# A change to a kernel

A Trainium2 kernel in raw Bass. Each change is traced through the code before it is run; then its result is given, and at the end why.

## The inputs

From the reference program:

~~~python
kernel_name = 'mk_cond_seq_d4_seqx_r4_11be6b'
~~~

The reference program's inputs, by name, type and shape:

~~~text
x: float32 [16, 256, 288]
cond_1152: float32 [16, 288]
L0_cond_P: float32 [288, 64]
L0_cond_W: float32 [2016, 288]
L0_cond_b: float32 [2016]
L1_cond_W_qkv: float32 [288, 864]
L1_cond_b_qkv: float32 [864]
L1_cond_W_proj: float32 [288, 288]
L1_cond_b_proj: float32 [288]
L1_cond_W_fc1: float32 [288, 1152]
L1_cond_b_fc1: float32 [1152]
L1_cond_W_fc2: float32 [1152, 288]
L1_cond_b_fc2: float32 [288]
L1_cond_W_ada: float32 [288, 1728]
L1_cond_b_ada: float32 [1728]
L2_cond_qkv_w: float32 [288, 864]
L2_cond_qkv_b: float32 [864]
L2_cond_out_w: float32 [288, 288]
L2_cond_out_b: float32 [288]
L2_cond_w1: float32 [288, 1152]
L2_cond_b1: float32 [1152]
L2_cond_w2: float32 [1152, 288]
L2_cond_b2: float32 [288]
L2_cond_ada_w: float32 [288, 1728]
L2_cond_ada_b: float32 [1728]
L3_cond_w_qkv: float32 [288, 864]
L3_cond_b_qkv: float32 [864]
L3_cond_w_proj: float32 [288, 288]
L3_cond_b_proj: float32 [288]
L3_cond_w_fc1: float32 [288, 1152]
L3_cond_b_fc1: float32 [1152]
L3_cond_w_fc2: float32 [1152, 288]
L3_cond_b_fc2: float32 [288]
L3_cond_w_ada: float32 [288, 1728]
L3_cond_b_ada: float32 [1728]
~~~

## The kernel

This version passes the check below. Parts that the changes do not touch are left out, as marked.

~~~python
from contextlib import ExitStack
import concourse.bass as bass
from concourse import mybir
F32 = mybir.dt.float32
F32R = mybir.dt.float32r
ALU = mybir.AluOpType
ACT = mybir.ActivationFunctionType
AX = mybir.AxisListType
P = 128
B, T, C = 16, 256, 288
R = 64
L = 3
H = 16
HD = C // H
KC, NCH = 96, 3
FF = 4 * C
# ... lines 17 to 24 stand in the diff
QK_USES, UP_USES = 3, 5
SCALE = float(HD) ** -0.5
def rotation_setup(nc, dram, keep):
    mods, u_twice, g_rot = keep["mods"], keep["u_twice"], keep["g_rot"]
    ident = keep["ident"]
    with ExitStack() as ctx:
        def sb(name, shape, dt=F32):
            return ctx.enter_context(nc.sbuf_tensor(name, shape, dt))
        def sem(name):
# ... lines 34 to 40 stand in the diff
        a_raw = sb("a_rows", [P, NPAIR, R])
        skew_mask = sb("skew_mask", [P, R])
# ... lines 43 to 53 left out
        ones = sb("ones", [R, P])
# ... lines 55 to 67 left out
        ps_a = ctx.enter_context(nc.psum_tensor("ps_a", [P, 2, 512], F32))
        ps_b = ctx.enter_context(nc.psum_tensor("ps_b", [P, 2, 512], F32))
        ada_ps = ctx.enter_context(nc.psum_tensor("ada_ps", [P, 2, 512], F32))
# ... lines 71 to 78 left out
        s_ada_out = sem("s_ada_out")
# ... lines 80 to 107 left out
        def elimination(engine, step, square=None):
# ... lines 109 to 164 left out
        def _(pe):
            mm = nc.tensor.matmul
            pe.wait_ge(s_p, 32)
            for c in range(NCH):
                last = mm(ps_a[0:R, 0, 0:R], p_nat[:, c, :], p_nat[:, c, :], start=c == 0, stop=c == NCH - 1)
# ... lines 170 to 179 left out
            def square(r, n):
                pe.wait_ge(s_sq, 2 * NPAIR * r + 2 * n + 14)
                bank = ps_a[:, n % 2, :]
                mm(bank[:, 0:P], f_mat[:, n, :], e_mat[:, n, :], start=True, stop=True)
                mm(bank[:, P:2 * P], e_mat[:, n, :], f_mat[:, n, :], start=True, stop=True).then_inc(s_sq_ps, 1)
# ... lines 185 to 187 left out
            for n in range(8):
# ... lines 189 to 191 left out
                for c in range(NCH):
                    k = KC + (c == NCH - 1)
                    last = mm(ps_b[0:B, n % 2, :], silu_c[0:k, c, :],
                              w_rot[0:k, c, n * 512:(n + 1) * 512], start=c == 0, stop=c == NCH - 1)
                last.then_inc(s_rot_ps, 1)
            def modulation(l, outputs):
# ... lines 198 to 213 stand in the diff
                                  start=c == 0, stop=c == NCH - 1)
                last.then_inc(s_ada_ps, 1)
            modulation(0, range(12))
            gate_rows(0)
            def product(out, lhs, rhs):
                for n in range(NPAIR):
                    last = mm(out[:, n // 4, (n % 4) * P:(n % 4 + 1) * P], lhs[:, n, :], rhs[:, n, :],
                              start=True, stop=True)
                last.then_inc(s_exp_ps, 1)
# ... lines 223 to 242 left out
            for c in range(NCH):
                last = mm(ps_a[0:KC, 0, c * R:(c + 1) * R], p_t[:, c * KC:(c + 1) * KC], c_t[:, 0, :],
# ... lines 245 to 253 left out
        def _(dve):
# ... lines 255 to 267 left out
            def step(j, parity, square, pairs):
# ... lines 269 to 294 left out
                V.reciprocal(c[6], c[5]).then_inc(s_top, 1)
                dve.wait_ge(s_top, 7 * j + 4)
                V.scalar_tensor_tensor(out=c[4], in0=c[2], scalar=beta, in1=top[:, bass.ds(j, 1)],
                                       op0=ALU.mult, op1=ALU.add).then_inc(s_top, 1)
                beside()
                dve.wait_ge(s_top, 7 * j + 6)
                V.tensor_scalar(c[7], c[4], c[6], lower[:, 0, bass.ds(j, 1)], ALU.mult, ALU.mult).then_inc(s_top, 1)
                dve.wait_ge(s_top, 7 * j + 7)
                V.scalar_tensor_tensor(out=top[:, :], in0=t[:, 0:R], scalar=c[7], in1=top[:, :],
                                       op0=ALU.mult, op1=ALU.add).then_inc(s_top, 1)
            def square(r, n):
                dve.wait_ge(s_sq_ps, NPAIR * r + n + 1)
                for m, part in ((e_mat, slice(0, P)), (f_mat, slice(P, 2 * P))):
                    V.scalar_tensor_tensor(out=m[:, n, :], in0=m[:, n, :], scalar=2.0, in1=ps_a[:, n % 2, part],
                                           op0=ALU.mult, op1=ALU.add).then_inc(s_sq, 1)
            steps = elimination(dve, step, square)
# ... lines 311 to 320 stand in the diff
            dve.wait_ge(s_a_ld, 32)
            dve.wait_ge(s_chain, 1)
            for half in range(2):
                h = slice(half * R, (half + 1) * R)
                V.tensor_tensor(a_pos[h, :, h], a_raw[h, :, :],
                                skew_mask[h, :].unsqueeze(1).to_broadcast([R, NPAIR, R]),
                                ALU.mult).then_inc(s_chain, 1)
            dve.wait_ge(s_chain, 3)
            V.tensor_scalar(a_neg[:, :, :], a_pos[:, :, :], -1.0, None, ALU.mult).then_inc(s_exp_sb, 1)
# ... lines 330 to 335 left out
            V.tensor_copy(a_sq[:, :, :], blocks(ps_a)).then_inc(s_exp_sb, 1)
# ... lines 337 to 378 left out
def apply_rotation(nc, dram, keep):
    ident, u_twice, g_rot = keep["ident"], keep["u_twice"], keep["g_rot"]
    with ExitStack() as ctx:
        def sb(name, shape, dt=F32):
            return ctx.enter_context(nc.sbuf_tensor(name, shape, dt))
        def sem(name):
            return ctx.enter_context(nc.semaphore(name))
# ... lines 386 to 391 left out
        xt_ps = [ctx.enter_context(nc.psum_tensor(f"xt_ps{i}", [P, 2, 512], F32)) for i in range(2)]
        z_ps = ctx.enter_context(nc.psum_tensor("z_ps", [P, 2, 512], F32))
# ... lines 394 to 489 left out
        def _(dve):
# ... lines 491 to 494 left out
            def step(m, k):
                i = AHEAD * m + k
                if k % 2 == 0 and follows(m, k, 2):
                    nc.vector.tensor_copy(g_now[:, (k // 2 + 1) % 2, :].unsqueeze(1),
                                          g_rot[:, bass.ds(2 * m + k // 2 + 1, 1), :]).then_inc(s_g, 1)
                for t in range(2):
# ... lines 501 to 503 left out
                    nc.vector.tensor_tensor(x_out[:, k % 2, t, :], d_ps[:, t, 0:C], x_in[:, k, t, :],
                                            ALU.add).then_inc(s_out, 1)
            batches(dve, step)
def layers(nc, dram, keep):
    ident, mods = keep["ident"], keep["mods"]
    with ExitStack() as ctx:
        def sb(name, shape, dt=F32):
# ... lines 511 to 524 stand in the diff
        x_out = sb("x_out", [P, 2, C])
        gated = sb("gated", [P, 2, C])
        gate_a = sb("gate_a", [P, C])
        gate_f = sb("gate_f", [P, C])
        stats = sb("stats", [P, 2, 6])
# ... lines 530 to 539 stand in the diff
        v_sb = sb("v_sb", [P, 2, H, 32])
        maxima = sb("maxima", [P, 2, 2, H // 2])
        neg_max = sb("neg_max", [H, T], F32R)
        probs = sb("probs", [P, 3, 2, 2, T])
# ... lines 544 to 548 left out
        scores = [ctx.enter_context(nc.psum_tensor(f"scores{i}", [P, 2, 2, T], F32)) for i in range(2)]
        pv_ps = ctx.enter_context(nc.psum_tensor("pv_ps", [P, 512], F32))
        sum_ps = ctx.enter_context(nc.psum_tensor("sum_ps", [P, 512], F32))
        att_ps = ctx.enter_context(nc.psum_tensor("att_ps", [P, 512], F32))
        mlp_ps = ctx.enter_context(nc.psum_tensor("mlp_ps", [P, 512], F32))
        qk_bank = (att_ps, mlp_ps, att_ps)
        token_bank = (mlp_ps, sum_ps)
        up_bank = (mlp_ps, sum_ps)
        spread_bank = (sum_ps, pv_ps)
        s_init = sem("s_init")
# ... lines 559 to 561 left out
        s_stage = [sem("s_stage0"), sem("s_stage1")]
        s_w_high = sem("s_w_high")
        s_w_low = sem("s_w_low")
# ... lines 565 to 572 left out
        s_xhat_a = sem("s_xhat_a")
        s_xhat_m = sem("s_xhat_m")
# ... lines 575 to 578 left out
        s_hhi_a = sem("s_hhi_a")
        s_hhi_m = sem("s_hhi_m")
        s_hlo_a = sem("s_hlo_a")
        s_hlo_m = sem("s_hlo_m")
# ... lines 583 to 587 left out
        s_v_ps = sem("s_v_ps")
# ... lines 589 to 612 left out
        s_x_st = sem("s_x_st")
        s_tick = [sem("s_tick_sp"), sem("s_tick_pool"), sem("s_tick_dve")]
# ... lines 615 to 632 stand in the diff
            with engine.Fori(0, L - 1) as l:
                half_step(l, 1)
# ... lines 635 to 652 left out
        def _(sp):
            def hold(semaphore, value):
                sp.wait_ge(semaphore, value)
                sp.sem_inc(s_tick[0], 1)
# ... lines 657 to 660 left out
            sp.dma_start(sel[:, :], dram["sel"]).then_inc(s_sel, 16)
            sp.dma_start(x_in[:, :, :], dram["out"][0]).then_inc(s_xin, 16)
            qk_rows = dram["qk_scratch"].rearrange("s a b c d t -> s (a b c d) t")
# ... lines 664 to 670 stand in the diff
                for i, made in enumerate((s_qk_hi, s_qk_lo)):
                    hold(made, 3 * it + 3)
                    if i == 0:
                        hold(s_stack, 192 * it + 16)
# ... lines 675 to 720 left out
            sp.wait_ge(s_x_st, 16 * B * (L + 1))
        @block.gpsimd
        def _(pool):
            tt = nc.gpsimd.tensor_tensor
# ... lines 725 to 730 left out
            def inverse_deviation(order, it):
                pool.wait_ge(s_var[order], 2 * it + 2)
                pool.sem_inc(s_tick[1], 1)
                nc.gpsimd.tensor_scalar(rstd[:, 0, :], mean_var[:, :, 1], EPS, None, ALU.add).then_inc(s_pow[order], 1)
                pool.wait_ge(s_pow[order], it + 1)
                tt(rstd[:, 1, :], rstd[:, 0, :], minus_half[:, :], ALU.pow).then_inc(s_rstd[order], 1)
# ... lines 737 to 761 stand in the diff
                low_weights("w_in", 0)
                inverse_deviation(0, 0)
                attention_low(0)
                inverse_deviation(0, 1)
                low_weights("w_out", 0)
                attention_low(1)
            def half_step(l, b):
                it = l * B + b
                before, after, after_next = neighbours(l, b)
# ... lines 771 to 790 left out
                if at(b, 0) and before:
                    low_weights("w_out", l)
                if before:
                    add_mlp(it - 1)
            def add_attention(it):
                pool.wait_ge(s_xmid, 16 * it + 16)
                for t in range(2):
# ... lines 798 to 805 stand in the diff
                    width = (tiles.stop - tiles.start) * T
                    pool.wait_ge(s_gelu, 2 * (UP_USES * it + n + 1))
                    low(hidden[1][:, tiles, :].rearrange("p a t -> p (a t)"), g_full[:, n % 2, 0:width],
                        hidden[0][:, tiles, :].rearrange("p a t -> p (a t)"), s_g_lo)
            def add_mlp(it):
                for t in range(2):
# ... lines 812 to 814 left out
                    tt(x_out[:, t, :], x_one[:, t, :], gated[:, t, :], ALU.add).then_inc(s_x_out, 1)
# ... lines 816 to 824 left out
        def _(act):
            act.sem_inc(s_exp, PRE_EXP)
            act.sem_inc(s_neg, PRE)
# ... lines 828 to 853 stand in the diff
                if n == 0:
                    act.wait_ge(s_qk_st, 64 * it + 16)
                tiles = slice(2 * n, min(2 * n + 2, QK_TILES))
                rows = QK_ROWS if tiles.stop < QK_TILES else 2 * C - QK_ROWS * (QK_TILES - 1)
                width = (tiles.stop - tiles.start) * T
                evict(qk[0][0:rows, tiles, :].rearrange("p a t -> p (a t)"), qk_bank[n][0:rows, 0:width], ACT.Copy)\
                    .then_inc(s_qk_hi, 1)
            def v_evict(it, kt):
                act.wait_ge(s_v_ps, 2 * it + kt + 1 + PRE)
# ... lines 863 to 882 left out
            def gelu(it, n):
# ... lines 884 to 888 left out
                width = (tiles.stop - tiles.start) * T
                bank = up_bank[n % 2]
# ... lines 891 to 902 left out
            def half_step(l, b):
                it = l * B + b
                before, after, after_next = neighbours(l, b)
                negate_maxima(it)
                for n in range(3):
# ... lines 908 to 911 left out
                    if n == 1 and at(b, 1):
                        high_weights("w_up", l, (0, 1))
                for u in range(2, 5):
                    exponentials(it, u)
                    if at(b, 1):
# ... lines 917 to 922 stand in the diff
                    high_weights("w_up", l, (5,))
# ... lines 924 to 952 left out
        def _(pe):
            mm = nc.tensor.matmul
# ... lines 955 to 957 left out
            for sm in (s_v_ps, s_up, s_max_ps, s_proj):
# ... lines 959 to 965 stand in the diff
                    a, c = s
                    for left, w in ((high, 0), (high, 1), (low_part, 0)):
# ... lines 968 to 984 stand in the diff
                else:
                    pe.wait_ge(s_h_a, NCH * it + 2)
# ... lines 987 to 993 stand in the diff
                        pe.wait_ge(s_proj_gated, 2 * it + 2 + PRE)
# ... lines 995 to 997 left out
                    transposes(it, mlp_ps, (2,), s_tr_m)
# ... lines 999 to 1004 stand in the diff
                    if m_between:
# ... lines 1006 to 1008 left out
                else:
# ... lines 1010 to 1031 stand in the diff
                if u < 2:
                    pe.wait_ge(s_exp, 8 * it - 1 + u + PRE_EXP)
                else:
                    pe.wait_ge(s_max, 8 * it + u - 1)
                for par in range(2):
                    r = slice(R * par, R * par + 3 * HD)
                    for qt in range(2):
                        last = mm(scores[u % 2][:, par, qt, :], q_stack[r, u, qt * P:(qt + 1) * P],
                                  k_stack[r, u, :], start=True, stop=True)
                last.then_inc(s_score, 1)
            def maxima_transposes(it, after):
                pe.wait_ge(s_max, 8 * it + 8)
                pe.wait_ge(s_h_a, NCH * (it + 2 if after else it + 1))
                pe.wait_ge(s_v, 2 * it + 2 + PRE)
                for qt in range(2):
                    last = nc.tensor.transpose(att_ps[0:H, qt * P:(qt + 1) * P],
                                               maxima[:, qt, :, :].rearrange("p a b -> p (a b)"), ident[:, :])
                last.then_inc(s_max_ps, 1)
            def shifted_unit(it, u):
# ... lines 1051 to 1054 left out
                for par in range(2):
                    r = slice(R * par, R * par + 3 * HD + 1)
                    for kt in range(2):
                        last = mm(scores[u % 2][:, par, kt, :], k_stack[r, u, kt * P:(kt + 1) * P],
                                  q_stack[r, u, :], start=True, stop=True)
                last.then_inc(s_st, 1)
            def weighted_values(it, g):
# ... lines 1062 to 1068 left out
                for kt in range(2):
                    for i in range(4):
                        u = 2 * g + i // 2
                        last = mm(pv_ps[32 * i:32 * i + 32, (g % 2) * T:(g % 2 + 1) * T], v_sb[:, kt, 4 * g + i, :],
                                  probs[:, u % 3, i % 2, kt, :], start=kt == 0, stop=kt == 1, tile_position=(0, 32 * i))
                last.then_inc(s_pv, 1)
            def spread_sums(it, half):
# ... lines 1076 to 1078 left out
                mm(spread_bank[half][:, :], sel[:, :], o_full[:, half, :], start=True, stop=True).then_inc(s_sum, 1)
            def projection(it, t):
# ... lines 1081 to 1083 left out
                split(token_bank[t][:, 0:C], o_att[0], o_att[1], w_out,
                      [(lambda o, g=g: o[:, g // 2, (g % 2) * T + t * P:(g % 2) * T + (t + 1) * P],
                        lambda w, g=g: w[:, g, :]) for g in range(NG)]).then_inc(s_proj, 1)
# ... lines 1087 to 1113 stand in the diff
                             [(lambda h, m=m: h[:, m, t * P:(t + 1) * P], lambda w, m=m: w[:, m, :]) for m in tiles],
                             start=False, stop=part == 1)
                if part == 1:
                    last.then_inc(s_down, 1)
            def weights_ready(name, l):
                pe.wait_ge(s_w_low, NP * l + OF[name].stop)
# ... lines 1120 to 1131 left out
            def half_step(l, b):
                it = l * B + b
                before, after, after_next = neighbours(l, b)
# ... lines 1135 to 1203 left out
            def epilogue():
# ... lines 1205 to 1209 left out
                for n in range(UP_USES):
                    up(it, n)
                for t in range(2):
                    down(it, t, 0)
                    down(it, t, 1)
            whole_run(pe, prologue, half_step, epilogue)
# ... lines 1216 to 1226 stand in the diff
                dve.sem_inc(sm, PRE)
            dve.sem_inc(s_down_gated, PRE2)
            def norm(order, it, x_tile, ready, done):
                for t in range(2):
                    if ready:
                        ready(t)
                    nc.vector.bn_stats(out=stats[:, t, :], in_=x_tile[:, t, :]).then_inc(s_stats[order], 1)
                for t in range(2):
                    dve.wait_ge(s_stats[order], 2 * it + t + 1)
                    dve.sem_inc(s_tick[2], 1)
                    nc.vector.bn_aggr(out=mean_var[:, t, :], in_=stats[:, t, :]).then_inc(s_var[order], 1)
            def x_hats(order, it, x_tile, done):
# ... lines 1239 to 1255 stand in the diff
                rows = QK_ROWS if tiles.stop < QK_TILES else 2 * C - QK_ROWS * (QK_TILES - 1)
                width = (tiles.stop - tiles.start) * T
                tt(qk[1][0:rows, tiles, :].rearrange("p a t -> p (a t)"), qk_bank[n][0:rows, 0:width],
                   qk[0][0:rows, tiles, :].rearrange("p a t -> p (a t)").bitcast(F32), ALU.subtract)\
# ... lines 1260 to 1269 left out
            def normalise(it, half):
                dve.wait_ge(s_inv, 2 * it + half + 1 + PRE)
                tt(o_full[:, half, :], o_full[:, half, :], inv_sum[:, half, :], ALU.mult).then_inc(s_o, 1)
# ... lines 1273 to 1275 left out
            def gate_projection(it):
                dve.wait_ge(s_gate_a, 16 * it + 16)
                for t in range(2):
                    dve.wait_ge(s_proj, 2 * it + t + 1 + PRE)
                    dve.wait_ge(s_x_out, 2 * it - 1 + t + PRE2)
                    tt(gated[:, t, :], token_bank[t][:, 0:C], gate_a[:, :], ALU.mult).then_inc(s_proj_gated, 1)
            def mlp_norm(it):
                norm(1, it, x_one, lambda t: dve.wait_ge(s_x_one, 2 * it + t + 1 + PRE), s_xhat_m)
# ... lines 1284 to 1290 stand in the diff
                dve.wait_ge(s_down, 2 * it + t + 1 + PRE)
                tt(gated[:, t, :], token_bank[t][:, 0:C], gate_f[:, :], ALU.mult).then_inc(s_down_gated, 1)
            def prologue():
                attention_norm(0)
                x_hats(0, 0, x_in, s_xhat_a)
# ... lines 1296 to 1304 left out
            def half_step(l, b):
                it = l * B + b
                before, after, after_next = neighbours(l, b)
# ... lines 1308 to 1349 left out
def _in_chunks(np, weight, bias):
    n = weight.shape[1]
    out = np.zeros((KC + 1, NCH, n), weight.dtype)
# ... lines 1353 to 1358 stand in the diff
        for i in range(4):
            out[32 * i:32 * i + HD, g] = weight[(4 * g + i) * HD:(4 * g + i + 1) * HD]
    out[HD, 0] = bias
    return out
_LAYERS = [
    dict(qkv=("L1_cond_W_qkv", "L1_cond_b_qkv"), out=("L1_cond_W_proj", "L1_cond_b_proj"),
         up=("L1_cond_W_fc1", "L1_cond_b_fc1"), down=("L1_cond_W_fc2", "L1_cond_b_fc2"),
         ada=("L1_cond_W_ada", "L1_cond_b_ada")),
    dict(qkv=("L2_cond_qkv_w", "L2_cond_qkv_b"), out=("L2_cond_out_w", "L2_cond_out_b"),
         up=("L2_cond_w1", "L2_cond_b1"), down=("L2_cond_w2", "L2_cond_b2"),
         ada=("L2_cond_ada_w", "L2_cond_ada_b")),
    dict(qkv=("L3_cond_w_qkv", "L3_cond_b_qkv"), out=("L3_cond_w_proj", "L3_cond_b_proj"),
         up=("L3_cond_w_fc1", "L3_cond_b_fc1"), down=("L3_cond_w_fc2", "L3_cond_b_fc2"),
         ada=("L3_cond_w_ada", "L3_cond_b_ada")),
]
def _layout(np, inputs):
    a = {k: np.asarray(v) for k, v in inputs.items()}
    f = np.float32
    upper = np.triu_indices(R, k=1)
    index = np.zeros((R, R), np.int64)
    index[upper] = np.arange(len(upper[0]))
    index = index + index.T
    signs = (np.triu(np.ones((R, R)), 1) - np.tril(np.ones((R, R)), -1)) * 2.0 ** -SQUARINGS
# ... lines 1382 to 1387 stand in the diff
        "cond_t": a["cond_1152"].T.reshape(NCH, KC, B).transpose(1, 0, 2),
# ... lines 1389 to 1400 stand in the diff
        "sel": selector,
    }
def build(nc, dram):
    dram["v_scratch"] = nc.dram_tensor("v_scratch", (B, R * R), F32, kind="Internal").ap()
    dram["gate_scratch"] = nc.dram_tensor("gate_scratch", (L, B, 2 * C), F32, kind="Internal").ap()
    dram["qk_scratch"] = nc.dram_tensor("qk_scratch", (2, 2, H // 2, 2, HD, T), F32, kind="Internal").ap()
# ... lines 1407 to 1413 stand in the diff
            rotation_setup(nc, dram, keep)
            apply_rotation(nc, dram, keep)
        layers(nc, dram, keep)
def kernel(**inputs):
# ... lines 1418 to 1422 left out
    arrays, dram = {}, {}
    for name, a in _layout(_np, inputs).items():
        arrays[f"in_{name}"] = _np.ascontiguousarray(a)
        dram[name] = nc.dram_tensor(f"in_{name}", a.shape, _mybir.dt.from_np(a.dtype), kind="ExternalInput").ap()
    dram["out"] = nc.dram_tensor("out_x", (B, P, 2, C), F32, kind="ExternalOutput").ap()
# ... lines 1428 to 1431 left out
~~~

## The check

Each version is built for the chip and then run in the instruction-level simulator with its race detector on. The run must end, and the outputs must be finite and agree with the reference within bounds. A version can fail by a data race, a semaphore race, a deadlock, NaN or inf, wrong values, a read of memory that it has not written, or a refusal by the build. The simulator fills memory that was never written with NaN and refuses most reads of bytes that still belong to an earlier tile. The race detector takes semaphore waits and drains, with what follows from them, as order. Queue order serves between TensorE's matmuls and transposes, except in the row-tile case below; on another engine it does not order a compute instruction's write after an earlier compute instruction's read, whatever the distance. It also counts as data races, when nothing orders them, two engines on one PSUM bank and 32-partition quadrant, reads included; two matmuls from different row tiles of one tiling mode into one bank and quadrant; and two Pool instructions in which different Q7 cores both read or both write the same 16 partitions, the cores being counted from each operand's start partition. A wait on an engine's compute instruction covers its earlier compute instructions. Most reads of SBUF or PSUM bytes last written under another tensor's name are refused, padding included.

## Change 1, to the kernel above

~~~diff
--- before.py
+++ after.py
@@ -17,8 +17,12 @@
 NPAIR = B // 2
 SQUARINGS = 8
 EPS = 1e-6
-MOD_COLUMNS = [k * C + c * KC for k in (0, 3, 1, 4) for c in range(NCH)]
-GATE_COLUMNS = [2 * C, 5 * C]
+MOD_KINDS = (0, 3, 1, 4)
+STACK = KC + 2
+STACK_LOW = slice(R, KC + 1)
+MOD_WIDTH = 2 * P + KC
+GATE_START = 4 * MOD_WIDTH
+ADA = GATE_START + 2 * C
 NG = H // 4
 NF = FF // P
 QK_ROWS, QK_TILES = 7 * HD, 5
@@ -34,7 +38,7 @@
             return ctx.enter_context(nc.semaphore(name))
         cond = sb("cond", [KC, NCH, B])
         silu_c = sb("silu_c", [KC + 1, NCH, B])
-        w_ada = sb("w_ada", [KC + 1, L, NCH, 6 * C])
+        w_ada = sb("w_ada", [KC + 1, L, NCH, ADA])
         gates = sb("gates", [B, L, 2 * C])
         w_rot = sb("w_rot", [KC + 1, NCH, R * R])
         v_rot = sb("v_rot", [B, R * R])
@@ -198,16 +202,17 @@
                 if 0 in outputs:
                     pe.wait_ge(s_wada[l], 16)
                     if l:
-                        pe.wait_ge(s_ada_out, 2 * l)
+                        pe.wait_ge(s_ada_out, 8 * l)
                         pe.wait_ge(s_gates, 2 * l)
                 for n in outputs:
-                    src = MOD_COLUMNS[n]
+                    src, width = n // 3 * MOD_WIDTH + n % 3 * P, (P, P, KC)[n % 3]
                     for c in range(NCH):
                         k = KC + (c == NCH - 1)
-                        mm(ada_ps[0:KC, 0, n * B:(n + 1) * B], w_ada[0:k, l, c, src:src + KC],
+                        mm(ada_ps[0:width, 0, n * B:(n + 1) * B], w_ada[0:k, l, c, src:src + width],
                            silu_c[0:k, c, :], start=c == 0, stop=c == NCH - 1)
             def gate_rows(l):
-                for n, src in enumerate(GATE_COLUMNS):
+                for n in range(2):
+                    src = GATE_START + n * C
                     for c in range(NCH):
                         k = KC + (c == NCH - 1)
                         last = mm(ada_ps[0:B, n, 192:192 + C], silu_c[0:k, c, :], w_ada[0:k, l, c, src:src + C],
@@ -311,10 +316,14 @@
             next(steps)
             def modulation_out(l):
                 dve.wait_ge(s_ada_ps, l + 1)
-                mp = ada_ps[0:KC, 0, 0:12 * B].rearrange("p (n b) -> p n b", b=B)
-                V.tensor_copy(mods[:, 0:6, l * B:(l + 1) * B], mp[:, 0:6, :]).then_inc(s_ada_out, 1)
-                V.tensor_scalar(mods[:, 6:12, l * B:(l + 1) * B], mp[:, 6:12, :], 1.0, None,
-                                ALU.add).then_inc(s_ada_out, 1)
+                out = ada_ps[:, 0, 0:12 * B].rearrange("p (k c b) -> p k c b", c=3, b=B)
+                here = slice(l * B, (l + 1) * B)
+                for rows, c in ((slice(0, P), slice(0, 2)), (slice(0, KC), slice(2, 3))):
+                    for k in range(2):
+                        V.tensor_copy(mods[rows, k, c, here], out[rows, k, c, :]).then_inc(s_ada_out, 1)
+                    for k in range(2, 4):
+                        V.tensor_scalar(mods[rows, k, c, here], out[rows, k, c, :], 1.0, None,
+                                        ALU.add).then_inc(s_ada_out, 1)
                 for n in range(2):
                     V.tensor_copy(gates[:, l, n * C:(n + 1) * C], ada_ps[0:B, n, 192:192 + C]).then_inc(s_gates, 1)
             modulation_out(0)
@@ -511,14 +520,14 @@
             return ctx.enter_context(nc.sbuf_tensor(name, shape, dt))
         def sem(name):
             return ctx.enter_context(nc.semaphore(name))
-        w_in = [sb(f"w_in{i}", [KC + 1, NCH, 3 * C], F32R) for i in range(2)]
+        w_in = [sb(f"w_in{i}", [P, 3 - i, 3 * C], F32R) for i in range(2)]
         w_out = [sb(f"w_out{i}", [P, NG, C], F32R) for i in range(2)]
-        w_up = [sb(f"w_up{i}", [KC + 1, NCH, FF], F32R) for i in range(2)]
+        w_up = [sb(f"w_up{i}", [P, 3 - i, FF], F32R) for i in range(2)]
         w_down = [sb(f"w_down{i}", [P, NF, C], F32R) for i in range(2)]
-        b_down = [sb(f"b_down{i}", [1, C], F32R) for i in range(2)]
+        b_down = sb("b_down", [R // 2 + 1, C], F32R)
         staging = sb("staging", [P, 2, 3 * C])
         sel = sb("sel", [P, P])
-        one_row = sb("one_row", [1, P], F32R)
+        ones = sb("ones_l", [R // 2 + 1, P], F32R)
         x_in = sb("x_in", [P, 2, C])
         x_mid = sb("x_mid", [P, 2, C])
         x_one = sb("x_one", [P, 2, C])
@@ -530,10 +539,10 @@
         mean_var = sb("mean_var", [P, 2, 2])
         rstd = sb("rstd", [P, 2, 2])
         minus_half = sb("minus_half", [P, 2])
-        x_hat = sb("x_hat", [P, 2, C])
-        h_full = sb("h_full", [KC, NCH, T])
-        h_att = [sb(f"h_att{i}", [KC + 1, NCH, T], F32R) for i in range(2)]
-        h_mlp = [sb(f"h_mlp{i}", [KC + 1, NCH, T], F32R) for i in range(2)]
+        x_hat = sb("x_hat", [P, 2, MOD_WIDTH])
+        h_full = sb("h_full", [P, 3, T])
+        h_att = [sb(f"h_att{i}", [P, 3 - i, T], F32R) for i in range(2)]
+        h_mlp = [sb(f"h_mlp{i}", [P, 3 - i, T], F32R) for i in range(2)]
         qk = [sb(f"qk{i}", [QK_ROWS, QK_TILES, T], F32R) for i in range(2)]
         q_stack = sb("q_stack", [P, H // 2, T], F32R)
         k_stack = sb("k_stack", [P, H // 2, T], F32R)
@@ -615,18 +624,28 @@
         block = ctx.enter_context(nc.Block())
         PRE_EXP, PRE_PV, G_PRE, PRE2, PRE = 2, 2, 2, 2, 1
         TRS = 2
-        pieces = [(w_in, (slice(0, KC + 1), c, slice(0, 3 * C)), "w_in", KC + 1, 3 * C) for c in range(NCH)]
-        pieces += [(w_out, (slice(0, P), slice(2 * n, 2 * n + 2), slice(0, C)), "w_out", P, 2 * C) for n in range(2)]
-        pieces += [(w_up, (slice(0, KC + 1), c, slice(n * 576, (n + 1) * 576)), "w_up", KC + 1, 576)
-                   for c in range(NCH) for n in range(2)]
-        pieces += [(w_down, (slice(0, P), slice(3 * n, 3 * n + 3), slice(0, C)), "w_down", P, 3 * C) for n in range(3)]
-        pieces += [(b_down, (slice(0, 1), slice(0, C)), "b_down", 1, C)]
+        def piece(name, high, low, low_rows, view, rows, cols):
+            return dict(name=name, high=high, low=low, low_rows=low_rows, view=view, rows=rows, cols=cols)
+        def chunks(name, pair, c, cols):
+            if c < 2:
+                return piece(name, pair[0][:, c, cols], pair[1][:, c, cols], slice(0, P), (slice(0, P), c, cols), P,
+                             cols.stop - cols.start)
+            stack = pair[0][0:STACK, 2, cols]
+            return piece(name, stack, stack, STACK_LOW, (slice(0, STACK), 2, cols), STACK, cols.stop - cols.start)
+        def groups(name, pair, n, size):
+            g = slice(size * n, size * n + size)
+            return piece(name, pair[0][:, g, :], pair[1][:, g, :], slice(0, P), (slice(0, P), g, slice(0, C)), P, size * C)
+        pieces = [chunks("w_in", w_in, c, slice(0, 3 * C)) for c in range(NCH)]
+        pieces += [groups("w_out", w_out, n, 2) for n in range(2)]
+        pieces += [chunks("w_up", w_up, c, slice(n * 576, n * 576 + 576)) for c in range(NCH) for n in range(2)]
+        pieces += [groups("w_down", w_down, n, 3) for n in range(3)]
+        pieces += [piece("b_down", b_down[:, :], b_down[:, :], slice(R // 2, R // 2 + 1), None, R // 2 + 1, C)]
         NP = len(pieces)
         OF = {name: range(a, b) for name, a, b in (("w_in", 0, 3), ("w_out", 3, 5), ("w_up", 5, 11), ("w_down", 11, 15))}
-        def staged(n, view):
-            _, _, _, rows, cols = pieces[n]
-            part = staging[0:rows, n % 2, 0:cols]
-            return part.rearrange("p (a c) -> p a c", c=C) if len(view) == 3 and isinstance(view[1], slice) else part
+        def staged(n):
+            p = pieces[n]
+            part = staging[0:p["rows"], n % 2, 0:p["cols"]]
+            return part.rearrange("p (a c) -> p a c", c=C) if p["name"] in ("w_out", "w_down") else part
         def whole_run(engine, prologue, half_step, epilogue):
             prologue()
             half_step(0, 0)
@@ -664,7 +683,7 @@
             gate_rows = dram["gate_scratch"].rearrange("l b c -> (l b) c")
             FULL = QK_ROWS * (QK_TILES - 1)
             def load_x_in(it, b):
-                hold(s_xhat_a, 2 * it)
+                hold(s_xhat_a, 4 * it)
                 hold(s_x_st, 16 * it + 16)
                 sp.dma_start(x_in[:, :, :], dram["out"][b]).then_inc(s_xin, 16)
             def stacks(it):
@@ -737,25 +756,25 @@
             def low(out, full, high, signal):
                 tt(out, full, high.bitcast(F32), ALU.subtract).then_inc(signal, 1)
             def stage(l, n):
-                _, view, name, rows, cols = pieces[n]
-                src = dram[name][bass.ds(l, 1)]
-                if name == "b_down":
-                    pool.dma_start(staging[0:1, n % 2, 0:C], src).then_inc(s_stage[n % 2], 16)
+                src = dram[pieces[n]["name"]][bass.ds(l, 1)]
+                if pieces[n]["name"] == "b_down":
+                    src = src.rearrange("l p c -> (l p) c")
                 else:
-                    src = src.rearrange("l p a c -> (l p) a c")[view]
-                    pool.dma_start(staged(n, view), src).then_inc(s_stage[n % 2], 16)
+                    src = src.rearrange("l p a c -> (l p) a c")[pieces[n]["view"]]
+                pool.dma_start(staged(n), src).then_inc(s_stage[n % 2], 16)
             def low_weights(name, l, last_layer=False):
                 for n in OF[name]:
-                    pair, view = pieces[n][0:2]
+                    p = pieces[n]
+                    rows = p["low_rows"]
                     pool.wait_ge(s_w_high, NP * l + n + 1)
-                    low(pair[1][view], staged(n, view), pair[0][view], s_w_low)
+                    low(p["low"][rows], staged(n)[rows], p["high"][rows], s_w_low)
                     follower = (l, n + 2) if n + 2 < NP else (l + 1, n % 2)
+                    pool.wait_ge(s_w_low, NP * l + n + 1)
                     if n + 2 < NP or not last_layer:
-                        pool.wait_ge(s_w_low, NP * l + n + 1)
                         stage(*follower)
             def attention_low(it):
-                pool.wait_ge(s_hhi_a, it + 1)
-                low(h_att[1][0:KC, :, :], h_full[:, :, :], h_att[0][0:KC, :, :], s_hlo_a)
+                pool.wait_ge(s_hhi_a, 3 * it + 2)
+                low(h_att[1][:, :, :], h_full[:, 0:2, :], h_att[0][:, 0:2, :], s_hlo_a)
             def prologue():
                 stage(0, 0)
                 stage(0, 1)
@@ -798,8 +817,8 @@
                     pool.wait_ge(s_proj_gated, 2 * it + t + 1 + PRE)
                     tt(x_one[:, t, :], x_mid[:, t, :], gated[:, t, :], ALU.add).then_inc(s_x_one, 1)
             def mlp_low(it):
-                pool.wait_ge(s_hhi_m, it + 1)
-                low(h_mlp[1][0:KC, :, :], h_full[:, :, :], h_mlp[0][0:KC, :, :], s_hlo_m)
+                pool.wait_ge(s_hhi_m, 3 * it + 2)
+                low(h_mlp[1][:, :, :], h_full[:, 0:2, :], h_mlp[0][:, 0:2, :], s_hlo_m)
             def hidden_low(it):
                 for n in range(UP_USES):
                     tiles = slice(2 * n, min(2 * n + 2, NF))
@@ -828,26 +847,28 @@
             act.sem_inc(s_neg_st, 16)
             act.sem_inc(s_v, PRE)
             act.sem_inc(s_o_full, PRE)
-            act.wait_ge(s_init, 6)
+            act.wait_ge(s_init, 4)
             evict = nc.scalar.activation
             def high_weights(name, l, which=None):
                 for n in OF[name] if which is None else [OF[name][k] for k in which]:
-                    pair, view = pieces[n][0:2]
                     act.wait_ge(s_stage[n % 2], 16 * (l * ((NP + 1 - n % 2) // 2) + n // 2 + 1))
-                    evict(pair[0][view], staged(n, view), ACT.Copy).then_inc(s_w_high, 1)
+                    evict(pieces[n]["high"], staged(n), ACT.Copy).then_inc(s_w_high, 1)
             def modulate(it, order, chunks):
                 bank = (att_ps, mlp_ps)[order]
                 for c in chunks:
                     act.wait_ge((s_tr_a, s_tr_m)[order], TRS * it + c // 2 + 1 + (PRE if order else 0))
-                    mod = [mods[:, base + 3 * order + c, bass.ds(it, 1)] for base in (6, 0)]
-                    evict(h_full[:, c, :], bank[0:KC, (c % 2) * T:(c % 2 + 1) * T], ACT.Identity, scale=mod[0],
+                    rows = P if c < 2 else KC
+                    mod = [mods[0:rows, kind + order, c, bass.ds(it, 1)] for kind in (2, 0)]
+                    evict(h_full[0:rows, c, :], bank[0:rows, (c % 2) * T:(c % 2 + 1) * T], ACT.Identity, scale=mod[0],
                           bias=mod[1]).then_inc((s_h_a, s_h_m)[order], 1)
             def attention_modulate(it, chunks, a_before, m_before):
                 if 0 in chunks:
                     if a_before is not None:
                         act.wait_ge(s_hlo_a, a_before)
+                        act.wait_ge(s_hhi_a, 3 * a_before)
                     if m_before is not None:
                         act.wait_ge(s_hlo_m, m_before + PRE)
+                        act.wait_ge(s_hhi_m, 3 * m_before)
                 modulate(it, 0, chunks)
             def qk_high(it, n):
                 act.wait_ge(s_qk_ps, QK_USES * it + n + 1)
@@ -917,6 +938,7 @@
                         high_weights("w_up", l, (u,))
                 if before:
                     act.wait_ge(s_hlo_a, it + 2 if after else it + 1)
+                    act.wait_ge(s_hhi_a, 3 * (it + 2 if after else it + 1))
                     modulate(it - 1, 1, (0, 1))
                 exponentials(it, 5)
                 if at(b, 1):
@@ -959,7 +981,7 @@
                 pe.sem_inc(sm, PRE)
             pe.sem_inc(s_tr_m, PRE)
             pe.wait_ge(s_sel, 16)
-            pe.wait_ge(s_init, 6)
+            pe.wait_ge(s_init, 4)
             def split(out, high, low_part, weights, steps, start=True, stop=True):
                 n, total = 0, 3 * len(steps)
                 for s in steps:
@@ -968,17 +990,21 @@
                         last = mm(out, a(left), c(weights[w]), start=start and n == 0, stop=stop and n == total - 1)
                         n += 1
                 return last
-            def rows(c):
-                return KC + (c == NCH - 1)
+            def channel_steps(w, h):
+                for c in range(2):
+                    for i, j in ((0, 0), (0, 1), (1, 0)):
+                        yield w[i][:, c, :], h[j][:, c, :]
+                yield w[0][0:STACK, 2, :], h[0][0:STACK, 2, :]
             def transposes(it, bank, chunks, done):
                 for c in chunks:
                     for t in range(2):
-                        last = nc.tensor.transpose(bank[0:KC, (c % 2) * T + t * P:(c % 2) * T + (t + 1) * P],
-                                                   x_hat[:, t, c * KC:(c + 1) * KC], ident[:, :])
+                        width = P if c < 2 else KC
+                        last = nc.tensor.transpose(bank[0:width, (c % 2) * T + t * P:(c % 2) * T + (t + 1) * P],
+                                                   x_hat[:, t, c * P:c * P + width], ident[:, :])
                 last.then_inc(done, 1)
             def attention_transposes(it, use, v_before=True):
                 if use == 0:
-                    pe.wait_ge(s_xhat_a, 2 * it + 2)
+                    pe.wait_ge(s_xhat_a, 4 * it + 4)
                     if v_before:
                         pe.wait_ge(s_v, 2 * it + PRE)
                     transposes(it, att_ps, (0, 1), s_tr_a)
@@ -987,7 +1013,7 @@
                     transposes(it, att_ps, (2,), s_tr_a)
             def mlp_transposes(it, use, qk_between):
                 if use == 0:
-                    pe.wait_ge(s_xhat_m, 2 * it + 2)
+                    pe.wait_ge(s_xhat_m, 4 * it + 4)
                     if qk_between:
                         pe.wait_ge(s_qk_lo, QK_USES * (it + 2) + 2)
                     else:
@@ -999,6 +1025,7 @@
             def qk_tiles(it, n, m_between=True):
                 if n == 0:
                     pe.wait_ge(s_hlo_a, it + 1)
+                    pe.wait_ge(s_hhi_a, 3 * it + 3)
                     pe.wait_ge(s_neg, it + PRE)
                     pe.wait_ge(s_h_a, NCH * it + NCH)
                 elif n == 1:
@@ -1010,22 +1037,19 @@
                     pe.wait_ge(s_qk_lo, QK_USES * it + 1)
                 for m in range(2 * n, min(2 * n + 2, QK_TILES)):
                     cols = slice(m * QK_ROWS, min((m + 1) * QK_ROWS, 2 * C))
-                    count = 0
-                    for c in range(NCH):
-                        for w, h in ((0, 0), (0, 1), (1, 0)):
-                            last = mm(qk_bank[n][0:cols.stop - cols.start, (m % 2) * T:(m % 2 + 1) * T],
-                                      w_in[w][0:rows(c), c, cols], h_att[h][0:rows(c), c, :],
-                                      start=count == 0, stop=count == 8)
-                            count += 1
+                    for count, (w, h) in enumerate(channel_steps(w_in, h_att)):
+                        last = mm(qk_bank[n][0:cols.stop - cols.start, (m % 2) * T:(m % 2 + 1) * T], w[:, cols], h,
+                                  start=count == 0, stop=count == 6)
                 last.then_inc(s_qk_ps, 1)
             def values(it, kt):
                 if kt == 0:
                     pe.wait_ge(s_qk_lo, QK_USES * it + QK_USES)
                 else:
                     pe.wait_ge(s_v, 2 * it + 1 + PRE)
-                split(att_ps[:, 0:C], h_att[0], h_att[1], w_in,
-                      [(lambda h, c=c: h[0:rows(c), c, kt * P:(kt + 1) * P],
-                        lambda w, c=c: w[0:rows(c), c, 2 * C:3 * C]) for c in range(NCH)]).then_inc(s_v_ps, 1)
+                for count, (w, h) in enumerate(channel_steps(w_in, h_att)):
+                    last = mm(att_ps[:, 0:C], h[:, kt * P:(kt + 1) * P], w[:, 2 * C:3 * C],
+                              start=count == 0, stop=count == 6)
+                last.then_inc(s_v_ps, 1)
             def score_unit(it, u):
                 if u == 0:
                     pe.wait_ge(s_stack, 192 * it + 192 + 16)
@@ -1087,27 +1111,23 @@
             def up(it, n):
                 if n == 0:
                     pe.wait_ge(s_hlo_m, it + 1 + PRE)
+                    pe.wait_ge(s_hhi_m, 3 * it + 3)
                     pe.wait_ge(s_h_m, NCH * it + NCH)
                 elif n == 1:
                     pe.wait_ge(s_inv, 2 * it + 3 + PRE) if not at(it, L * B - 1) else None
                 else:
                     pe.wait_ge(s_gelu, 2 * (UP_USES * it + n - 1))
                 for m in range(2 * n, min(2 * n + 2, NF)):
-                    count = 0
-                    for c in range(NCH):
-                        for w, h in ((0, 0), (0, 1), (1, 0)):
-                            last = mm(up_bank[n % 2][:, (m % 2) * T:(m % 2 + 1) * T],
-                                      w_up[w][0:rows(c), c, m * P:(m + 1) * P],
-                                      h_mlp[h][0:rows(c), c, :], start=count == 0, stop=count == 8)
-                            count += 1
+                    for count, (w, h) in enumerate(channel_steps(w_up, h_mlp)):
+                        last = mm(up_bank[n % 2][:, (m % 2) * T:(m % 2 + 1) * T], w[:, m * P:(m + 1) * P], h,
+                                  start=count == 0, stop=count == 6)
                 last.then_inc(s_up, 1)
             def down(it, t, part):
                 tiles = range(0, 6) if part == 0 else range(6, NF)
                 if part == 0:
                     pe.wait_ge(s_gelu, 2 * (UP_USES * it + UP_USES))
                     pe.wait_ge(s_g_lo, UP_USES * it + 3 + G_PRE)
-                    for w in range(2):
-                        mm(token_bank[t][:, 0:C], one_row[:, :], b_down[w][:, :], start=w == 0, stop=False)
+                    mm(token_bank[t][:, 0:C], ones[:, :], b_down[:, :], start=True, stop=False)
                 else:
                     pe.wait_ge(s_g_lo, UP_USES * it + UP_USES + G_PRE)
                 last = split(token_bank[t][:, 0:C], hidden[0], hidden[1], w_down,
@@ -1216,11 +1236,9 @@
         @block.vector
         def _(dve):
             tt = nc.vector.tensor_tensor
-            nc.vector.memset(one_row[:, :].bitcast(F32), 1.0).then_inc(s_init, 1)
-            nc.vector.memset(h_att[0][:, :, :].bitcast(F32), 1.0).then_inc(s_init, 1)
-            nc.vector.memset(h_att[1][:, :, :].bitcast(F32), 0.0).then_inc(s_init, 1)
-            nc.vector.memset(h_mlp[0][:, :, :].bitcast(F32), 1.0).then_inc(s_init, 1)
-            nc.vector.memset(h_mlp[1][:, :, :].bitcast(F32), 0.0).then_inc(s_init, 1)
+            nc.vector.memset(ones[:, :].bitcast(F32), 1.0).then_inc(s_init, 1)
+            nc.vector.memset(h_att[0][:, 2, :].bitcast(F32), 1.0).then_inc(s_init, 1)
+            nc.vector.memset(h_mlp[0][:, 2, :].bitcast(F32), 1.0).then_inc(s_init, 1)
             nc.vector.memset(v_sb[:, :, :, :], 1.0).then_inc(s_init, 1)
             nc.vector.memset(k_stack[:, :, :].bitcast(F32), 1.0).then_inc(s_kinit, 1)
             for sm in (s_proj_gated, s_inv):
@@ -1239,17 +1257,27 @@
                 dve.wait_ge(s_var[order], 2 * it + 2)
                 dve.wait_ge(s_rstd[order], it + 1)
                 for t in range(2):
-                    nc.vector.tensor_scalar(x_hat[:, t, :], x_tile[:, t, :], mean_var[:, t, 0:1], rstd[:, 1, t:t + 1],
-                                            ALU.subtract, ALU.mult).then_inc(done, 1)
+                    for out, part in ((x_hat[:, t, 0:C], x_tile[:, t, :]),
+                                      (x_hat[:, t, C:MOD_WIDTH].rearrange("p (n c) -> p n c", n=2),
+                                       x_tile[:, t, 2 * P:C].unsqueeze(1).to_broadcast([P, 2, C - 2 * P]))):
+                        nc.vector.tensor_scalar(out, part, mean_var[:, t, 0:1], rstd[:, 1, t:t + 1],
+                                                ALU.subtract, ALU.mult).then_inc(done, 1)
             def attention_norm(it):
                 def ready(t):
                     if t == 0:
                         dve.wait_ge(s_xin, 16 * it + 16)
                 norm(0, it, x_in, ready, s_xhat_a)
+            def high(h, it, done):
+                low_rows = slice(C - 2 * P, 2 * (C - 2 * P))
+                nc.vector.tensor_copy(h[0:KC, 2, :], h_full[0:KC, 2, :]).then_inc(done, 1)
+                nc.vector.tensor_copy(h[:, 0:2, :], h_full[:, 0:2, :]).then_inc(done, 1)
+                dve.wait_ge(done, 3 * it + 1)
+                tt(h[low_rows, 2, :], h_full[low_rows, 2, :], h[low_rows, 2, :].bitcast(F32), ALU.subtract)\
+                    .then_inc(done, 1)
             def attention_high(it):
                 dve.wait_ge(s_h_a, NCH * it + NCH)
                 dve.wait_ge(s_v_ps, 2 * it + PRE)
-                nc.vector.tensor_copy(h_att[0][0:KC, :, :], h_full[:, :, :]).then_inc(s_hhi_a, 1)
+                high(h_att[0], it, s_hhi_a)
             def qk_low(it, n):
                 dve.wait_ge(s_qk_hi, QK_USES * it + n + 1)
                 tiles = slice(2 * n, min(2 * n + 2, QK_TILES))
@@ -1284,7 +1312,7 @@
             def mlp_high(it):
                 dve.wait_ge(s_h_m, NCH * it + NCH)
                 dve.wait_ge(s_up, UP_USES * it + PRE)
-                nc.vector.tensor_copy(h_mlp[0][0:KC, :, :], h_full[:, :, :]).then_inc(s_hhi_m, 1)
+                high(h_mlp[0], it, s_hhi_m)
             def gate_down(it, t):
                 if t == 0:
                     dve.wait_ge(s_gate_f, 16 * it + 16)
@@ -1353,6 +1381,18 @@
     out[0:KC] = weight.reshape(NCH, KC, n).transpose(1, 0, 2)
     out[KC, NCH - 1] = bias
     return out
+def _stacked(np, weight, bias):
+    tail = weight[2 * P:]
+    out = np.zeros((P, 3, weight.shape[1]), weight.dtype)
+    out[:, 0], out[:, 1] = weight[0:P], weight[P:2 * P]
+    out[0:STACK, 2] = np.concatenate([tail, tail, tail, bias[None], bias[None]])
+    return out
+def _modulation(np, weight, bias):
+    columns = []
+    for k in MOD_KINDS:
+        columns += list(range(k * C, k * C + 2 * P)) + 3 * list(range(k * C + 2 * P, (k + 1) * C))
+    columns += list(range(2 * C, 3 * C)) + list(range(5 * C, 6 * C))
+    return _in_chunks(np, weight[:, columns], bias[columns])
 def _by_head(np, weight, bias):
     out = np.zeros((P, NG, C), weight.dtype)
     for g in range(NG):
@@ -1382,6 +1422,9 @@
     selector = np.zeros((P, P), f)
     for i in range(4):
         selector[32 * i + HD, 32 * i:32 * i + 32] = 1.0
+    b_down = np.zeros((L, R // 2 + 1, C), f)
+    for n, w in enumerate(_LAYERS):
+        b_down[n, [0, R // 2]] = a[w["down"][1]]
     pick = lambda key, lay: np.stack([lay(np, a[w[key][0]], a[w[key][1]]) for w in _LAYERS])
     return {
         "x": a["x"].reshape(B, 2, P, C).transpose(0, 2, 1, 3),
@@ -1389,12 +1432,12 @@
         "p_t": a["L0_cond_P"].T,
         "p_nat": a["L0_cond_P"].reshape(NCH, KC, R).transpose(1, 0, 2),
         "w_rot": _in_chunks(np, a["L0_cond_W"].T[:, index.reshape(-1)], a["L0_cond_b"][index.reshape(-1)]),
-        "w_ada": pick("ada", _in_chunks),
-        "w_in": pick("qkv", _in_chunks),
+        "w_ada": pick("ada", _modulation),
+        "w_in": pick("qkv", _stacked),
         "w_out": pick("out", _by_head),
-        "w_up": pick("up", _in_chunks),
+        "w_up": pick("up", _stacked),
         "w_down": np.stack([a[w["down"][0]].reshape(NF, P, C).transpose(1, 0, 2) for w in _LAYERS]),
-        "b_down": np.stack([a[w["down"][1]] for w in _LAYERS]),
+        "b_down": b_down,
         "ident": np.eye(P, dtype=f),
         "lower": np.stack([np.tril(np.ones((R, R), f), -1), -np.tril(np.ones((R, R), f), -1)], axis=1),
         "skew_mask": np.concatenate([signs, signs]).astype(f),
@@ -1407,7 +1450,7 @@
     with ExitStack() as ctx:
         def sb(name, shape):
             return ctx.enter_context(nc.sbuf_tensor(name, shape, F32))
-        keep = {"ident": sb("ident", [P, P]), "mods": sb("mods", [KC, 12, L * B])}
+        keep = {"ident": sb("ident", [P, P]), "mods": sb("mods", [P, 4, 3, L * B])}
         with ExitStack() as inner:
             for name, shape in (("u_twice", [KC, NCH, P]), ("g_rot", [P, NPAIR, C])):
                 keep[name] = inner.enter_context(nc.sbuf_tensor(name, shape, F32))
~~~

### Trace

1. Hunks in order.
- Constants: MOD_WIDTH 352, GATE_START 1408, ADA 1984, STACK 98, STACK_LOW 64:97.
- `w_ada` widens from 1728 to 1984 columns. The `ada_ps` matmuls take widths 128/128/96, and the s_ada_out wait becomes 8*l.
- `modulation_out` makes eight writes into `mods` [128,4,3,48].
- `w_in`, `w_up`, `h_att`, `h_mlp` become [P, 3-i, ...]; `b_down` and `ones` have 33 rows; `x_hat` is 352 wide; `h_full` is [P,3,T].
- `pieces` are dicts; `staged`, `stage`, `low_weights` follow, and the s_w_low wait leaves its `if`.
- s_xhat waits go to 4 per step, s_hhi to 3 per step, s_init from 6 to 4.
- `channel_steps` yields seven matmuls; the bias in `down` is one matmul. DVE gets `high` and doubled `x_hats`. The host layouts change.

2. Modulation columns. Output n starts at `n // 3 * MOD_WIDTH + n % 3 * P`: n=0→0, 1→128, 2→256 (96 wide), 3→352, 11→1312, ending at 1408. `_modulation` lays 256 columns plus three copies of the 32-column tail per kind, 352 each, then 2C and 5C gate blocks from 1408 to 1984. Both agree. In PSUM the twelve groups use columns 0..191 and gate rows 192..479, so bank 0 is not overrun. Each group finishes before the next `start=True`.

3. Does the DVE read unwritten PSUM? `out[rows,k,c,:]` reads 128 rows only for c 0:2, written 128 wide, and 96 rows for c=2. Increments: two row sets times four kinds is 8, matching `8 * l`. Kinds 2 and 3 get +1.0 and are the scales (1, 4); `for kind in (2, 0)` picks scale, then shift, with `+ order`. `mods[0:rows, ...]` keeps c=2 within rows 0:96.

4. Space. `w_ada` goes from 62208 to 71424 bytes per partition, growth 9216. The printed setup tensors with `ident`, `mods`, `g_rot`, `u_twice`, `w_rot` (49152) and `v_rot` (16384) sum to about 160000 bytes, of roughly 212992 usable. The declarations at lines 43 to 67 are mostly left out, so the total cannot be formed. In `layers`, the low halves of w_in and w_up each lose a chunk: that part shrinks.

5. The weight stack. `_stacked` puts tail, tail, tail, bias, bias in rows 0..97. ACT copies all 98 as high. Pool replaces 64:97 with staged minus high: rows 64..95 become low weights, row 96 low bias, row 97 remains high bias. The activation stack must be high, low, high, 1, 1. `high` copies rows 0:96 of chunk 2, then overwrites 32:64 with full minus high; rows 96 and 97 come from `memset(h_att[0][:, 2, :]..., 1.0)`. The single K=98 matmul therefore yields hi·hi + hi·lo + lo·hi + bias. Chunks 0 and 1 add three matmuls each, seven in all, so `stop=count == 6` is right.

6. Is row 32:64 of the stack safe on DVE? The first copy is increment 3*it+1, and `dve.wait_ge(done, 3 * it + 1)` precedes the subtraction. At it=0 the wait is 1, at it=20 it is 61. Both inputs start at partition 32, one quadrant. The memset before the first copy is ordered through ACT's `wait_ge(s_init, 4)` and then s_h_a: ones, h_att, h_mlp, v_sb give exactly 4.

7. Pool's `attention_low` waits 3*it+2, the increment of the second copy, so chunks 0:2 are ready. It touches chunks 0:2 only while DVE may still write chunk 2: disjoint bytes. PE could now start without the tail, since s_hlo_a no longer implies the third increment; `pe.wait_ge(s_hhi_a, 3 * it + 3)` and the s_hhi_m twin in `up` close that.

8. Can ACT overwrite `h_full` while the DVE subtraction reads it? Pool's low no longer covers that read. `act.wait_ge(s_hhi_a, 3 * a_before)`, `3 * m_before`, and `3 * (it + 2 if after else it + 1)` before `modulate(it - 1, 1, (0, 1))` each match the neighbouring s_hlo count. s_hlo_m carries PRE, and no printed line pre-increments s_hhi_m; every printed s_hhi_m target is also free of PRE. At it=0 the first MLP high waits for its own 1, so a hang would not arise.

9. Overwriting h_att[0] at it+1: DVE waits s_v_ps 2*(it+1)+PRE, which follows the last `values` reads. PE had waited s_hlo_a, so Pool's earlier read is behind it too. The MLP pair closes likewise through s_up. Dropping the memsets of h_att[1] and h_mlp[1] leaves nothing unwritten, as `low` fills [P,2,T] whole.

10. Staging. Pieces number 3+2+6+3+1 = 15, so w_down's range 11..15 includes b_down at 14. Followers: 13→(l+1,1), 14→(l+1,0); slots match. Slot 0 has 8 loads per layer and slot 1 has 7, as in ACT's formula.

11. Q7 core shift. The low for n=2, 9, 10 starts at partition 64, and for 14 at 32, so different cores serve those partitions than in an operand starting at 0. The Trainium skill's GPSIMD page says consecutive Pool instructions are no barrier between cores. The wait now outside the `if`, `pool.wait_ge(s_w_low, NP * l + n + 1)`, follows every low, the last layer included. Partition spans 64..96 and 32..32 stay in bounds.

12. Does ACT's next-layer high over rows 64:97 race Pool's earlier low? ACT waits s_stage for the new load, which Pool issued after waiting for that low. PE's reads are kept away by waits partly left out, but those already guarded the high tensor. `weights_ready` waits for all lows before PE reads.

13. b_down: rows 0 and 32 hold the bias, the rest zero. High copies 33 rows, low rewrites row 32, and ones times both gives high + low once. Its K=33 matmul starts the bank and PE order serves; it is not of one tiling mode with the K=128 matmuls.

14. x_hats: t=0,1 with two writes each give 4 increments; waits 4*it+4 and `hold(s_xhat_a, 4 * it)` agree. Columns 288:352 are two broadcasts of 256:288, so the third transpose reads 256:352 as three copies, 96 rows. The first two now write all 128 rows of the same banks, which qk tiles (126 rows) already used in every quadrant.

15. Forecast: no printed line yields a fault. The riskiest new access is the DVE subtraction on rows 32:64 of chunk 2, closed by its own wait and by the s_hhi waits on PE and ACT. What remains is setup space of unknown total and any unseen wait on a recounted semaphore. A pass is expected.

Verdict before the run: it passes the check (chance of passing: 83 in 100).

### Result

The version passed the check.

## Why change 1 passed

A near version failed with a data race:

~~~text
RaceCondition: Serialization hazard (Pool instruction with Q7 core 2 reading SBUF partitions 32-47 then Pool instruction with Q7 core 0 reading SBUF partitions 32-47): the earlier instruction is Pool instruction #657 and engine Pool is only synchronized with Pool instructions through #655 when the current instruction issues; two Q7 cores both reading, or both writing, the same 16 SBUF partitions at the same time can corrupt data and hang the Pool engine (seen on trn2 hardware). Make the Pool engine wait for the earlier instruction's completion before it issues the current one.
Earlier instruction:
[cut]
~~~

From that version to this one:

~~~diff
--- before.py
+++ after.py
@@ -770,6 +770,6 @@
                     low(p["low"][rows], staged(n)[rows], p["high"][rows], s_w_low)
                     follower = (l, n + 2) if n + 2 < NP else (l + 1, n % 2)
+                    pool.wait_ge(s_w_low, NP * l + n + 1)
                     if n + 2 < NP or not last_layer:
-                        pool.wait_ge(s_w_low, NP * l + n + 1)
                         stage(*follower)
             def attention_low(it):
~~~

The break was easiest at Pool's move from the `w_down` pieces to `b_down`. The change gives `b_down` the low rows `slice(R // 2, R // 2 + 1)`, so its low instruction starts at partition 32 and core 0 serves it. The piece before it, n=13, covers all 128 partitions from start 0, so core 2 serves 32-47.

In the near version `pool.wait_ge(s_w_low, NP * l + n + 1)` stood under `if n + 2 < NP or not last_layer:`. With NP = 15 and `last_layer` set, n=13 gives 15 < 15, which is false, so no wait on Pool's own result lay between the two. The remaining wait on `s_w_high` is for ACT's copy. The message reports core 2 and then core 0, both reading 32-47, which fits n=13 followed by n=14: of the weight lows only n=14 starts at partition 32, and the lines that differ change nothing but the waits after n=13 and n=14 in the last layer.

Moving the wait out of the `if` orders every low before the next Pool instruction, and before whatever follows n=14. The entries into n=2 and n=9 were already covered, since n=1 and n=8 satisfy n + 2 < 15. The deciding rule is in the message and the check: two Q7 cores must not both read, or both write, the same 16 partitions without a completion wait. The GPSIMD page agrees that consecutive Pool instructions are no barrier between cores.

On a chip. No chip run of this version is shown, and a pass in the simulator leaves that open.

The trace in hindsight. The forecast was right. Step 11 decided it: it found that lows starting at 64 and 32 are served by other cores and closed this with the wait now outside the `if`. It did not work out that only the waits after n=13 and n=14 in the last layer depended on the move. Step 15 ranked the DVE subtraction on rows 32:64 as the riskiest access, while the recorded failure lies at step 11's place. 

Step 4 left the setup space total open and step 12 rested on left-out PE waits. The pass settles both for the build and the simulator, along with the unseen recounted waits of step 15.

To carry over. When a Pool instruction's operand start partition changes, check that a wait on Pool's own completion separates it from neighbours with another start, on every branch, including the last-layer case where a conditional skips the wait.
